# Graph convolution, two routed expert layers and adjacency-weighted tanh attention

A Trainium2 kernel in raw Bass, and a series of changes to it. Each change is traced through the code, then its result is given.

The kernel runs graph convolution, a first expert layer, attention, a second expert layer and a combine over 16 graphs of 512 nodes, with hand-placed counted semaphores as the only order between engines inside a phase. In the attention phase, `project` computes the projected rows, which go to `xp`, and their transpose, which goes to `xpth` and `xptl`, split into high and low float32r parts. `project_c` multiplies that transpose by the block-diagonal `cd` into `p_s[:, f, :]`, and `evac_c` on the scalar engine and `split_c` on the vector engine turn the result into `xcth` and `xctl`. For each of the 8 units of a graph, `scores` fills the four 2048-byte banks of `p_s`, one per head; the vector engine multiplies by `adj`, the scalar engine applies Tanh, and `values` accumulates into `p_o`. The vector engine clears `cd` and `member` at the start and counts the clears on `init`.

## The inputs

The reference program's inputs, by name, type and shape:

~~~text
x: float32 [16, 512, 256]
adj: float32 [16, 512, 512]
L0_gnn_W1: float32 [256, 256]
L0_gnn_b1: float32 [256]
L0_gnn_W2: float32 [256, 256]
L0_gnn_b2: float32 [256]
L0_gnn_W3: float32 [256, 256]
L0_gnn_b3: float32 [256]
L0_ffn_Wr: float32 [8, 256]
L0_ffn_br: float32 [8]
L0_ffn_W1: float32 [8, 256, 512]
L0_ffn_b1: float32 [8, 512]
L0_ffn_W2: float32 [8, 512, 256]
L0_ffn_b2: float32 [8, 256]
L1_gnn_Wp: float32 [8, 256, 32]
L1_gnn_bp: float32 [8, 32]
L1_gnn_C: float32 [8, 32, 32]
L1_ffn_gate_w: float32 [64, 256]
L1_ffn_w1: float32 [64, 256, 128]
L1_ffn_w3: float32 [64, 256, 128]
L1_ffn_w2: float32 [64, 128, 256]
L1_ffn_sw1: float32 [256, 256]
L1_ffn_sw3: float32 [256, 256]
L1_ffn_sw2: float32 [256, 256]
~~~

## The kernel

This version passes the check below. Parts that the changes do not touch are left out, as marked.

~~~python
from contextlib import ExitStack
import numpy as np
import concourse.bass as bass
from concourse import mybir
F32 = mybir.dt.float32
F32R = mybir.dt.float32r
BF16 = mybir.dt.bfloat16
I32 = mybir.dt.int32
U32 = mybir.dt.uint32
ALU = mybir.AluOpType
ACT = mybir.ActivationFunctionType
AX = mybir.AxisListType.X
P = 128
B, N, D = 16, 512, 256
T = N // P
TB = T // 2
KD = D // P
TOK = B * N
E0, H0 = 8, 512
KH0 = H0 // P
BLK = 512
REGION = TOK + BLK
SPARE = E0 * REGION
NBLK = 2 * TOK // BLK + E0
NTHR = TOK // BLK
PAIRS = 2 * TOK // P
HEADS, DH = 8, 32
GRP = 2
HG = HEADS // GRP
E1, H1, CAP = 64, 128, 512
HS = 256
KHS = HS // P
ROUTE_SCALE = 2.5
SKIP = float(1 << 20)
EPS = 1e-5
C_ID, C_TRI, C_ONE, C_IOTA, C_THR, C_BLK, C_END = np.cumsum([0, P, P, P, E1, NTHR, NBLK])
# ... lines 37 to 47 left out
def build(nc, a, out):
    with ExitStack() as whole:
        def sb(ctx, name, shape, dt=F32):
            return ctx.enter_context(nc.sbuf_tensor(name, shape, dt))
# ... lines 52 to 65 left out
        moe0_in = nc.dram_tensor("moe0_in", [SPARE + BLK, D], F32).ap()
        moe0_out = nc.dram_tensor("moe0_out", [NBLK * BLK, D], F32).ap()
        moe1_in = nc.dram_tensor("moe1_in", [E1 * CAP, D], F32).ap()
        moe1_out = nc.dram_tensor("moe1_out", [E1 * CAP, D], F32).ap()
# ... lines 70 to 77 left out
def own_wait(eng, mark):
    eng.sem_inc(mark, 1)
def exact(pe, out, lhs, rhs, start, stop):
    (lh, ll), (rh, rl) = lhs, rhs
    pe.matmul(out, lh, rh, start=start, stop=False)
    pe.matmul(out, lh, rl, start=False, stop=False)
    return pe.matmul(out, ll, rh, start=False, stop=stop)
def low_part(dve, low, whole, high):
    return dve.tensor_tensor(low, whole, high.bitcast(F32), ALU.subtract)
def transposes(pe, dst, src, ident, ready):
# ... lines 88 to 111 left out
def gcn_phase(nc, a, m, sb):
    x, adj, ident = m["x"], m["adj"], m["ident"]
    with ExitStack() as ctx:
        def sem(name):
            return ctx.enter_context(nc.semaphore("a_" + name))
        mark_dve, mark_pool, mark_sp = sem("mark_dve"), sem("mark_pool"), sem("mark_sp")
        def psum(name, shape):
            return ctx.enter_context(nc.psum_tensor("a_" + name, shape, F32))
# ... lines 120 to 172 left out
        ROUTE_STEPS = 12
        block = ctx.enter_context(nc.Block())
        @block.sync
        def _(sp):
            def load_x(b, h):
                sp.dma_start(x[:, bass.ds(b * T, T), :], a["x"][:, bass.ds(b * T, T), :]).then_inc(s_x[h], 16)
            load_x(0, 0)
            sp.dma_start(m["consts"][:], a["consts"]).then_inc(s_const, 16)
            for dst, name in ((w[:, 0], "w1"), (w[:, 1], "w2"), (w[:, 2], "w3"), (bias[:, 0, :], "b1"),
                              (bias[:, 1, :], "b2"), (wr[:], "wr")):
                sp.dma_start(dst, a[name]).then_inc(s_w, 16)
            sp.dma_start(bias3[:], a["b3"].partition_broadcast(P)).then_inc(s_w, 16)
            sp.dma_start(br[:], a["br"].partition_broadcast(P)).then_inc(s_w, 16)
            sp.wait_ge(init_pool, 2)
            zero_rows = m["moe1_in"].rearrange("(i p t) d -> i p (t d)", p=P, t=T)
            def graph(q, h, first, last):
                b = 2 * q + h
                if not (first or (h == 1 and isinstance(q, int) and q == 0)):
                    sp.wait_ge(adj_lo, 2 * (b - 1))
                sp.dma_start(adj[:, h], a["adj"][b]).then_inc(s_in[h], 16)
                if not first:
                    load_x(b, h)
                for i in range(E1 // B):
                    sp.dma_start(zero_rows[b * (E1 // B) + i], zeros[:]).then_inc(s_zero, 16)
            pairs(sp, B, graph)
            sp.dma_start(m["moe0_in"][SPARE:SPARE + BLK, :].rearrange("(p t) d -> p (t d)", p=P),
                         zeros[:]).then_inc(s_zero, 16)
            sp.wait_ge(s_zero, 16 * (E1 + 1))
# ... lines 201 to 217 left out
            def graph(q, h, first, last):
                b = 2 * q + h
                if not last:
                    scale1(b + 1)
                pool.wait_ge(xn1_ready, b + 1)
                if first:
                    pool.wait_ge(s_w, 16 * 8)
                for t in range(T):
                    ins = pool.tensor_tensor(x[:, b * T + t, :], x[:, b * T + t, :], bias3[:], ALU.add)
                ins.then_inc(biased, 1)
                pool.wait_ge(ln2_step, 2 * b + 2)
                norm_scale(pool, mv2, m["half"], rs2, ln2_rs, 2 * b, mark_pool)
                if not first:
                    scatter(q - 1 + h, 1 - h)
# ... lines 232 to 291 left out
            def graph(q, h, first, last):
                b = 2 * q + h
                support(b, 0)
                pe.wait_ge(adj_lo, 2 * b + 2)
                if not first:
                    pe.wait_ge(x1_ready, TB * b)
                aggregate(b, 0, h)
                if not first:
                    pe.wait_ge(xn2_ready, b)
                    transposes(pe, p_tr, xn2[:, 1 - h], ident, tr2_done)
                support(b, 1)
                if not first:
                    route_logits(b - 1)
                aggregate(b, 1, h)
                support(b, 2)
                if not last:
                    transpose_in(b + 1, 1 - h)
                aggregate_out(b, h)
                if not first:
                    route_counts(b - 1)
# ... lines 312 to 322 left out
        def _(act):
            def evac_in(b):
                act.wait_ge(tr1_done, b + 1)
                act.activation(fh[:], p_tr[:], ACT.Copy).then_inc(in_hi, 1)
            def split_adj(q, h, part):
                if part == 0:
                    act.wait_ge(s_in[h], 16 * (q + 1))
                rows = slice(part * TB, (part + 1) * TB)
                act.activation(adjh[:, h, rows, :], adj[:, h, rows, :], ACT.Copy).then_inc(adj_hi, 1)
            def evac_support(b, layer):
                for c in range(TB):
# ... lines 334 to 343 left out
            def evac_router(b):
                act.wait_ge(tr2_done, b + 1)
                act.activation(xt2[:], p_tr[:], ACT.Copy).then_inc(xt2_ready, 1)
            def exps(b):
                act.wait_ge(lg_ready, b + 1)
                act.activation(ex[:], lg[:], ACT.Exp).then_inc(ex_ready, 1)
            def graph(q, h, first, last):
                b = 2 * q + h
                evac_support(b, 0)
                if not last:
                    split_adj(q + h, 1 - h, 0)
                evac_layer(b, 0)
                if not first:
                    evac_router(b - 1)
                evac_support(b, 1)
                if not last:
                    split_adj(q + h, 1 - h, 1)
                evac_layer(b, 1)
                evac_support(b, 2)
                if not last:
                    evac_in(b + 1)
                if not first:
                    exps(b - 1)
            act.wait_ge(s_w, 16 * 8)
            act.activation(wh[:], w[:], ACT.Copy).then_inc(w_hi, 1)
            split_adj(0, 0, 0)
            split_adj(0, 0, 1)
# ... lines 371 to 375 left out
        def _(dve):
# ... lines 377 to 393 left out
            def split_in(b):
                dve.wait_ge(in_hi, b + 1)
                low_part(dve, fl[:], p_tr[:], fh[:]).then_inc(in_lo, 1)
            def split_adj(b, h, part):
                dve.wait_ge(adj_hi, 2 * b + part + 1)
                rows = slice(part * TB, (part + 1) * TB)
                low_part(dve, adjl[:, h, rows, :], adj[:, h, rows, :], adjh[:, h, rows, :]).then_inc(adj_lo, 1)
            def split_support(b, layer):
                for c in range(TB):
                    dve.wait_ge(sup_hi, 3 * TB * b + TB * layer + c + 1)
                    two = slice(2 * c, 2 * c + 2)
                    low_part(dve, supl[:, two, :], p_sup[:, two, :], suph[:, two, :]).then_inc(sup_lo, 1)
            def split_layer(b, layer):
                for f in range(KD):
                    dve.wait_ge(feat_ready, 4 * b + 2 * layer + f + 1)
                    low_part(dve, fl[:, f, :], feat[:, f, :], fh[:, f, :]).then_inc(feat_lo, 1)
            def residual_stats(q, h):
                b = 2 * q + h
# ... lines 412 to 480 left out
            def graph(q, h, first, last):
                b = 2 * q + h
                split_support(b, 0)
                if not last:
                    norm1_stats(q + h, 1 - h)
                split_layer(b, 0)
                if not last:
                    split_adj(b + 1, 1 - h, 0)
                split_support(b, 1)
                if not last:
                    norm1_apply(b + 1)
                split_layer(b, 1)
                if not last:
                    split_adj(b + 1, 1 - h, 1)
                split_support(b, 2)
                if not last:
                    split_in(b + 1)
                if not first:
                    route_choose(b - 1)
                residual_stats(q, h)
                if not first:
                    route_rows(q - 1 + h, 1 - h)
                norm2_apply(q, h)
            norm1_stats(0, 0)
            norm1_apply(0)
            dve.wait_ge(w_hi, 1)
            low_part(dve, wl[:], w[:], wh[:]).then_inc(w_lo, 1)
            split_adj(0, 0, 0)
            split_adj(0, 0, 1)
# ... lines 510 to 513 left out
def count_before(pe, m, count, member, done):
    pe.matmul(count[:], m["tri"][:], member[:], start=True, stop=False, skip_group_check=True)
    for t in range(T):
        mm = pe.matmul(count[:, t + 1:T + 1, :], m["ones"][:],
                       member[:, t:t + 1, :].broadcast_to([P, T - t, member.shape[2]]),
                       start=False, stop=(t == T - 1), skip_group_check=True)
    mm.then_inc(done, 1)
def moe0_phase(nc, a, m, sb):
    ident = m["ident"]
    with ExitStack() as ctx:
        def sem(name):
            return ctx.enter_context(nc.semaphore("b_" + name))
        mark_dve, mark_pool, mark_sp = sem("mark_dve"), sem("mark_pool"), sem("mark_sp")
        def psum(name, shape):
            return ctx.enter_context(nc.psum_tensor("b_" + name, shape, F32))
# ... lines 529 to 565 left out
        def _(pool):
            pool.memset(zeros[:], 0.0).then_inc(zeroed, 1)
        @block.vector
        def _(dve):
# ... lines 570 to 619 left out
            def split_in(j):
                dve.wait_ge(xh_ready, j + 1)
                low_part(dve, xl[:], p_tr[:], xh[:]).then_inc(xl_ready, 1)
                dve.wait_ge(w1h_ready, j + 1)
                low_part(dve, w1l[:], w1[:], w1h[:]).then_inc(w1l_ready, 1)
            def one(q, h, first, last):
                j = 2 * q + h
                dve.wait_ge(w2h_ready, j + 1)
                low_part(dve, w2l[:], w2[:], w2h[:]).then_inc(w2l_ready, 1)
                for c in range(KH0):
                    dve.wait_ge(ht_ready, KH0 * j + c + 1)
                    low_part(dve, hl[:, c, :], ht[:, c, :], hh[:, c, :]).then_inc(hl_ready, 1)
                if not last:
                    split_in(j + 1)
                if not (isinstance(q, int) and q == 0):
                    dve.wait_ge(s_out[h], 16 * q)
                dve.wait_ge(s_bias[h], 32 * (q + 1))
# ... lines 637 to 643 left out
        def _(sp):
# ... lines 645 to 663 left out
            def one(q, h, first, last):
                j = 2 * q + h
                if not last:
# ... lines 667 to 676 left out
                    load(w2[:], a["moe0_w2"], e, w2_in)
                if not (last or (h == 0 and isinstance(q, int) and q == NBLK // 2 - 1)):
                    sp.wait_ge(tr_done, j + 1)
                    own_wait(sp, mark_sp)
# ... lines 681 to 697 left out
        def _(pe):
            def turn(q, h):
                pe.wait_ge(s_rows[h], 16 * (q + 1))
                transposes(pe, p_tr, xin[:, h], ident, tr_done)
            def one(q, h, first, last):
                j = 2 * q + h
                pe.wait_ge(xl_ready, j + 1)
                pe.wait_ge(w1l_ready, j + 1)
                for c in range(KH0):
                    for k in range(KD):
                        col = slice(k * H0 + c * P, k * H0 + (c + 1) * P)
                        mm = exact(pe, p_h[:, c, :], (w1h[:, col], w1l[:, col]), (xh[:, k, :], xl[:, k, :]),
                                   k == 0, k == KD - 1)
                    mm.then_inc(h_done, 1)
                if not last:
                    turn(q + h, 1 - h)
                pe.wait_ge(w2l_ready, j + 1)
                for t in range(T):
                    tok = slice(t * P, (t + 1) * P)
                    if not first and t % 2 == 0:
                        pe.wait_ge(y_ready, TB * (j - 1) + t // 2 + 1)
                    for c in range(KH0):
                        if t == 0:
                            pe.wait_ge(hl_ready, KH0 * j + c + 1)
                        col = slice(c * D, (c + 1) * D)
                        mm = exact(pe, p_y[:, t, :], (hh[:, c, tok], hl[:, c, tok]), (w2h[:, col], w2l[:, col]),
                                   c == 0, c == KH0 - 1)
                    if t % 2:
                        mm.then_inc(y_done, 1)
            turn(0, 0)
            pairs(pe, NBLK, one)
        @block.scalar
        def _(act):
            def split_in(j):
                act.wait_ge(tr_done, j + 1)
                act.activation(xh[:], p_tr[:], ACT.Copy).then_inc(xh_ready, 1)
                act.wait_ge(w1_in, 16 * (j + 1))
                act.activation(w1h[:], w1[:], ACT.Copy).then_inc(w1h_ready, 1)
            def one(q, h, first, last):
                j = 2 * q + h
                act.wait_ge(w2_in, 16 * (j + 1))
                if not first:
                    act.wait_ge(y_done, TB * j)
                act.activation(w2h[:], w2[:], ACT.Copy).then_inc(w2h_ready, 1)
                act.wait_ge(s_bias[h], 32 * (q + 1))
                for c in range(KH0):
                    act.wait_ge(h_done, KH0 * j + c + 1)
                    act.activation(hh[:, c, :], p_h[:, c, :], ACT.Gelu, bias=b1[:, h, c:c + 1]).then_inc(hh_ready, 1)
                    act.activation(ht[:, c, :], p_h[:, c, :], ACT.Gelu, bias=b1[:, h, c:c + 1]).then_inc(ht_ready, 1)
                if not last:
                    split_in(j + 1)
            split_in(0)
            pairs(act, NBLK, one)
def attention_phase(nc, a, m, sb):
    x, adj, ident = m["x"], m["adj"], m["ident"]
    with ExitStack() as ctx:
        def sem(name):
            return ctx.enter_context(nc.semaphore("c_" + name))
        mark_dve, mark_pool, mark_sp = sem("mark_dve"), sem("mark_pool"), sem("mark_sp")
        def psum(name, shape):
            return ctx.enter_context(nc.psum_tensor("c_" + name, shape, F32))
        wp = sb(ctx, "c_wp", [P, KD, D])
        bpc = sb(ctx, "c_bpc", [P, GRP])
        bpr = sb(ctx, "c_bpr", [P, D])
        cd = sb(ctx, "c_cd", [P, GRP, P])
        cdh, cdl = sb(ctx, "c_cdh", [P, GRP, P], F32R), sb(ctx, "c_cdl", [P, GRP, P], F32R)
        wg = sb(ctx, "c_wg", [P, KD, E1])
        ws1, ws3 = sb(ctx, "c_ws1", [P, KD, HS]), sb(ctx, "c_ws3", [P, KD, HS])
        ws2 = sb(ctx, "c_ws2", [P, KHS, D])
        g = sb(ctx, "c_g", [P, 2 * T, D])
        grow = sb(ctx, "c_grow", [P, 2 * T], U32)
        ggate = sb(ctx, "c_ggate", [P, 2 * T])
        xn = sb(ctx, "c_xn", [P, T, D])
        xn3 = sb(ctx, "c_xn3", [P, 2, T, D])
        xt = sb(ctx, "c_xt", [P, KD, N])
        xt3 = sb(ctx, "c_xt3", [P, KD, N])
        st1, mv1, rs1 = sb(ctx, "c_st1", [P, T, 6]), sb(ctx, "c_mv1", [P, T, 2]), sb(ctx, "c_rs1", [P, T])
        st3, mv3, rs3 = sb(ctx, "c_st3", [P, T, 6]), sb(ctx, "c_mv3", [P, T, 2]), sb(ctx, "c_rs3", [P, T])
        xp = sb(ctx, "c_xp", [P, T, D])
        xpth, xptl = sb(ctx, "c_xpth", [P, GRP, N], F32R), sb(ctx, "c_xptl", [P, GRP, N], F32R)
        xcth, xctl = sb(ctx, "c_xcth", [P, GRP, N], F32R), sb(ctx, "c_xctl", [P, GRP, N], F32R)
        att = sb(ctx, "c_att", [P, 2, HG, N])
        ot = sb(ctx, "c_ot", [P, GRP, N])
        sh = sb(ctx, "c_sh", [P, KHS, N])
        sg = sb(ctx, "c_sg", [P, T, E1])
        top = sb(ctx, "c_top", [P, T, 8])
        idx = sb(ctx, "c_idx", [P, T, 8], U32)
        idf = sb(ctx, "c_idf", [P, 2, T])
        oh = sb(ctx, "c_oh", [P, 2, T, E1])
        member = sb(ctx, "c_member", [P, T + 1, E1], BF16)
        pos = sb(ctx, "c_pos", [P, T, E1])
        own = sb(ctx, "c_own", [P, 2, T, E1])
        ownpos = sb(ctx, "c_ownpos", [P, 2, T])
        fits = sb(ctx, "c_fits", [P, 2, T])
        inside = sb(ctx, "c_inside", [P, 2, T])
        srow = sb(ctx, "c_srow", [P, 2, T])
        gsum = sb(ctx, "c_gsum", [P, 2, T])
        gk = sb(ctx, "c_gk", [P, 2, T])
        rows = sb(ctx, "c_rows", [P, 2, 2, T], U32)
        p_s = psum("p_s", [P, HG, N])
        p_o = psum("p_o", [P, GRP, N])
        p_w = psum("p_w", [P, 2, 512])
        p_w_tok = p_w[:].rearrange("p a (c d) -> p (a c) d", d=D)
        p_s_tok = p_s[:, 0:2, :].rearrange("p a (c d) -> p (a c) d", d=D)
        logit = p_w[:, 0, 0:T * E1].rearrange("p (t e) -> p t e", t=T)
        count = p_w[:, 1, 0:(T + 1) * E1].rearrange("p (t e) -> p t e", t=T + 1)
        s_w, s_in, init = sem("w"), [sem("in0"), sem("in1")], sem("init")
        grow_ready, gathered, x2_step = sem("grow"), sem("gathered"), sem("x2_step")
        ln1_step, ln1_rs, xn_ready = sem("ln1_step"), sem("ln1_rs"), sem("xn_ready")
# ... lines 807 to 810 left out
        cd_hi, cd_lo = sem("cd_hi"), sem("cd_lo")
        xct_done, xct_hi, xct_lo = sem("xct_done"), sem("xct_hi"), sem("xct_lo")
        s_done, prod_ready, att_ready, av_done = sem("s_done"), sem("prod_ready"), sem("att_ready"), sem("av_done")
        ot_ready, back_done, x3_ready = sem("ot_ready"), sem("back_done"), sem("x3_ready")
        log_done, sg_ready, sg_step = sem("log_done"), sem("sg_ready"), sem("sg_step")
# ... lines 816 to 819 left out
        UNITS = GRP * T
        NW = 8 + HEADS
        ROUTE_STEPS = 17
        block = ctx.enter_context(nc.Block())
        @block.sync
        def _(sp):
            for dst, name in ((wp[:], "wp"), (bpc[:], "bpc"), (wg[:], "wg"), (ws1[:], "ws1"),
                              (ws3[:], "ws3"), (ws2[:], "ws2")):
                sp.dma_start(dst, a[name]).then_inc(s_w, 16)
            sp.dma_start(bpr[:], a["bp"].partition_broadcast(P)).then_inc(s_w, 16)
            sp.wait_ge(init, 1)
            for i in range(HEADS):
                r = DH * (i % HG)
                sp.dma_start(cd[r:r + DH, i // HG, r:r + DH], a["ct"][i]).then_inc(s_w, 16)
            def graph(q, h, first, last):
                b = 2 * q + h
                if not (isinstance(q, int) and q == 0):
                    sp.wait_ge(prod_ready, 2 * UNITS * (b - 1))
                sp.dma_start(adj[:, h], a["adj"][b]).then_inc(s_in[h], 16)
            pairs(sp, B, graph)
        @block.gpsimd
        def _(pool):
# ... lines 842 to 851 left out
            def graph(q, h, first, last):
                b = 2 * q + h
                if not (last or (isinstance(q, int) and q == B // 2 - 1)):
                    gather(b + 2)
                if not last:
                    scale1(b + 1)
                pool.wait_ge(ln3_step, 2 * b + 2)
                norm_scale(pool, mv3, m["half"], rs3, ln3_rs, 2 * b, mark_pool)
                pool.wait_ge(rows_ready, b + 1)
                own_wait(pool, mark_pool)
                for k in range(2):
                    for t in range(T):
                        pool.indirect_dma_start(
                            out=m["moe1_in"], out_offset=bass.IndirectOffsetOnAxis(ap=rows[:, h, k, t:t + 1], axis=0),
                            in_=xn3[:, h, t, :], in_offset=None, bounds_check=E1 * CAP - 1, oob_is_err=False)\
                            .then_inc(scattered[h], 16)
            gather(0)
            scale1(0)
            gather(1)
            pairs(pool, B, graph)
            for h in range(2):
                pool.wait_ge(scattered[h], 16 * 2 * T * (B // 2))
        @block.tensor
        def _(pe):
            pe.wait_ge(s_w, 16 * (7 + HEADS))
            pe.wait_ge(init, 2)
            pe.wait_ge(cd_lo, 1)
            def project(b):
                pe.wait_ge(xn_ready, b + 1)
                transposes(pe, p_s[:, 0:2, :], xn, ident, tr_done)
                pe.wait_ge(xt_ready, b + 1)
                for t in range(T):
                    for k in range(KD):
                        mm = pe.matmul(p_s_tok[:, t, :], xt[:, k, t * P:(t + 1) * P], wp[:, k, :],
                                       start=(k == 0), stop=(k == KD - 1))
                    if t % 2:
                        mm.then_inc(xp_done, 1)
                for f in range(GRP):
                    for k in range(KD):
                        mm = pe.matmul(p_s[:, 2 + f, :], wp[:, k, f * P:(f + 1) * P], xt[:, k, :],
                                       start=(k == 0), stop=(k == KD - 1))
                    mm.then_inc(xpt_done, 1)
            def project_c(b):
                pe.wait_ge(xp_ready, TB * b + TB)
                for f in range(GRP):
                    pe.wait_ge(xpt_lo, GRP * b + f + 1)
                    exact(pe, p_s[:, f, :], (cdh[:, f, :], cdl[:, f, :]), (xpth[:, f, :], xptl[:, f, :]), True, True)\
                        .then_inc(xct_done, 1)
            def graph(q, h, first, last):
                b = 2 * q + h
                pe.wait_ge(xct_lo, GRP * b + GRP)
                def scores(u):
                    f, t = u // T, u % T
                    tok = slice(t * P, (t + 1) * P)
                    for c in range(2):
                        if u > 0:
                            pe.wait_ge(prod_ready, 2 * (UNITS * b + u - 1) + c + 1)
                        for n, (left, right) in enumerate(((xpth, xcth), (xpth, xctl), (xptl, xcth))):
                            for i in (2 * c, 2 * c + 1):
                                r = slice(DH * i, DH * i + DH)
                                mm = pe.matmul(p_s[:, i, :], left[r, f, tok], right[r, f, :],
                                               start=(n == 0), stop=(n == 2))
                        mm.then_inc(s_done, 1)
                def values(u):
                    f, t = u // T, u % T
                    pe.wait_ge(att_ready, 2 * (UNITS * b + u) + 2)
                    for i in range(HG):
                        c = DH * (HG * f + i)
                        mm = pe.matmul(p_o[DH * i:DH * i + DH, f, :], xp[:, t, c:c + DH], att[:, u % 2, i, :],
                                       start=(t == 0), stop=(t == T - 1))
                    mm.then_inc(av_done, 1)
                scores(0)
                for u in range(1, UNITS):
                    scores(u)
                    values(u - 1)
                values(UNITS - 1)
                if not first:
                    pe.wait_ge(x4_ready, TB * b)
                for f in range(GRP):
                    pe.wait_ge(ot_ready, GRP * b + f + 1)
                    for t in range(T):
                        mm = pe.transpose(p_w_tok[:, t, f * P:(f + 1) * P], ot[:, f, t * P:(t + 1) * P], ident)
                mm.then_inc(back_done, 1)
                if not last:
# ... lines 936 to 946 left out
                for c in range(KHS):
                    for k in range(KD):
                        pe.matmul(p_s[:, 2 + c, :], ws1[:, k, c * P:(c + 1) * P], xt3[:, k, :],
                                  start=(k == 0), stop=(k == KD - 1))
                    for k in range(KD):
                        mm = pe.matmul(p_o[:, c, :], ws3[:, k, c * P:(c + 1) * P], xt3[:, k, :],
                                       start=(k == 0), stop=(k == KD - 1))
                    mm.then_inc(up_done, 1)
                pe.wait_ge(member_ready, b + 1)
                count_before(pe, m, count, member, count_done)
                pe.wait_ge(sg_step, ROUTE_STEPS * b + 8)
                for t in range(T):
                    for c in range(KHS):
                        if t == 0:
                            pe.wait_ge(hs_ready, KHS * b + c + 1)
                        mm = pe.matmul(p_w_tok[:, t, :], sh[:, c, t * P:(t + 1) * P], ws2[:, c, :],
                                       start=(c == 0), stop=(c == KHS - 1))
                    if t % 2:
                        mm.then_inc(down_done, 1)
            project(0)
            project_c(0)
            pairs(pe, B, graph)
        @block.scalar
        def _(act):
            act.wait_ge(s_w, 16 * (7 + HEADS))
            act.wait_ge(init, 2)
            act.activation(cdh[:], cd[:], ACT.Copy).then_inc(cd_hi, 1)
            def evac_in(b):
                act.wait_ge(tr_done, b + 1)
                act.activation(xt[:], p_s[:, 0:2, :], ACT.Copy).then_inc(xt_ready, 1)
                for f in range(GRP):
                    act.wait_ge(xpt_done, GRP * b + f + 1)
                    act.activation(xpth[:, f, :], p_s[:, 2 + f, :], ACT.Identity, bias=bpc[:, f:f + 1])\
                       .then_inc(xpt_hi, 1)
            def evac_c(b, f):
                act.wait_ge(xct_done, GRP * b + f + 1)
                act.activation(xcth[:, f, :], p_s[:, f, :], ACT.Copy).then_inc(xct_hi, 1)
            def graph(q, h, first, last):
                b = 2 * q + h
                for u in range(UNITS):
                    for i in range(2):
                        n = 2 * (UNITS * b + u) + i + 1
                        act.wait_ge(prod_ready, n)
                        part = att[:, u % 2, 2 * i:2 * i + 2, :]
                        act.activation(part, part, ACT.Tanh).then_inc(att_ready, 1)
                act.wait_ge(av_done, UNITS * b + UNITS)
                for f in range(GRP):
                    act.activation(ot[:, f, :], p_o[:, f, :], ACT.Relu).then_inc(ot_ready, 1)
                if not last:
                    evac_in(b + 1)
                act.wait_ge(tr3_done, b + 1)
                act.activation(xt3[:], p_w[:], ACT.Copy).then_inc(xt3_ready, 1)
                if not last:
                    evac_c(b + 1, 0)
                act.wait_ge(log_done, b + 1)
                act.activation(sg[:], logit, ACT.Exp, scale=-1.0).then_inc(sg_ready, 1)
                for c in range(KHS):
                    act.wait_ge(up_done, KHS * b + c + 1)
                    act.activation(sh[:, c, :], p_s[:, 2 + c, :], ACT.Silu).then_inc(sh_ready, 1)
                if not last:
                    evac_c(b + 1, 1)
            evac_in(0)
            evac_c(0, 0)
            evac_c(0, 1)
            pairs(act, B, graph)
        @block.vector
        def _(dve):
            def fetch(b):
                dve.tensor_copy(ggate[:], m["gate0"][:, bass.ds(b * 2 * T, 2 * T)])
                dve.tensor_copy(grow[:], m["rows0"][:, bass.ds(b * 2 * T, 2 * T)]).then_inc(grow_ready, 1)
            fetch(0)
            dve.memset(cd[:], 0.0).then_inc(init, 1)
            dve.memset(member[:], 0.0).then_inc(init, 1)
            dve.wait_ge(s_w, 16 * (7 + HEADS))
            def add_moe0(b, fetch_next):
                dve.wait_ge(gathered, 16 * 2 * T * (b + 1))
                dve.wait_ge(grow_ready, b + 1)
                for k in range(2):
                    for t in range(T):
                        if k == 1:
                            dve.wait_ge(x2_step, 2 * T * b + t + 1)
                        dve.scalar_tensor_tensor(out=x[:, b * T + t, :], in0=g[:, k * T + t, :],
                                                 scalar=ggate[:, k * T + t:k * T + t + 1],
                                                 in1=x[:, b * T + t, :], op0=ALU.mult, op1=ALU.add)\
                           .then_inc(x2_step, 1)
                dve.wait_ge(x2_step, 2 * T * (b + 1))
                if fetch_next:
                    fetch(b + 1)
            def norm1_apply(b):
                dve.wait_ge(ln1_rs, 2 * b + 2)
                norm_apply(dve, x, b, mv1, rs1, xn, xn_ready)
            def evac_projection(b):
                for c in range(TB):
                    dve.wait_ge(xp_done, TB * b + c + 1)
                    dve.tensor_tensor(xp[:, 2 * c:2 * c + 2, :], p_s_tok[:, 2 * c:2 * c + 2, :],
                                      bpr[:].unsqueeze(1).broadcast_to([P, 2, D]), ALU.add).then_inc(xp_ready, 1)
            def split_projection(b):
                for f in range(GRP):
                    dve.wait_ge(xpt_hi, GRP * b + f + 1)
                    dve.scalar_tensor_tensor(out=xptl[:, f, :], in0=p_s[:, 2 + f, :], scalar=bpc[:, f:f + 1],
                                             in1=xpth[:, f, :].bitcast(F32), op0=ALU.add, op1=ALU.subtract)\
                       .then_inc(xpt_lo, 1)
            def split_c(b, f):
                dve.wait_ge(xct_hi, GRP * b + f + 1)
                low_part(dve, xctl[:, f, :], p_s[:, f, :], xcth[:, f, :]).then_inc(xct_lo, 1)
            dve.wait_ge(cd_hi, 1)
            low_part(dve, cdl[:], cd[:], cdh[:]).then_inc(cd_lo, 1)
            add_moe0(0, True)
            norm_stats(dve, x, 0, st1, mv1, ln1_step, 0, mark_dve)
            norm1_apply(0)
            evac_projection(0)
            split_projection(0)
            split_c(0, 0)
            split_c(0, 1)
            def graph(q, h, first, last):
                b = 2 * q + h
                dve.wait_ge(s_in[h], 16 * (q + 1))
                for u in range(UNITS):
                    t = u % T
                    if u >= 2:
                        dve.wait_ge(av_done, UNITS * b + u - 1)
                    for i in range(2):
                        dve.wait_ge(s_done, 2 * (UNITS * b + u) + i + 1)
                        ins = dve.tensor_tensor(att[:, u % 2, 2 * i:2 * i + 2, :], p_s[:, 2 * i:2 * i + 2, :],
                                                adj[:, h, t, :].unsqueeze(1).broadcast_to([P, 2, N]), ALU.mult)
                        ins.then_inc(prod_ready, 1)
                    if u == 1 and not last:
                        add_moe0(b + 1, not (isinstance(q, int) and q == B // 2 - 1))
                    if u == 3 and not last:
                        norm_stats(dve, x, b + 1, st1, mv1, ln1_step, 2 * (b + 1), mark_dve)
                    if u == 5 and not last:
                        norm1_apply(b + 1)
                dve.wait_ge(back_done, b + 1)
                xb = x[:, bass.ds(b * T, T), :]
                dve.tensor_tensor(xb, xb, p_w_tok, ALU.add).then_inc(x3_ready, 1)
                dve.wait_ge(x3_ready, b + 1)
                if not (isinstance(q, int) and q == 0):
                    dve.wait_ge(scattered[h], 16 * 2 * T * q)
                norm_stats(dve, x, b, st3, mv3, ln3_step, 2 * b, mark_dve)
# ... lines 1086 to 1160 left out
def moe1_phase(nc, a, m, sb):
    ident = m["ident"]
    with ExitStack() as ctx:
        def sem(name):
            return ctx.enter_context(nc.semaphore("d_" + name))
        mark_dve, mark_pool, mark_sp = sem("mark_dve"), sem("mark_pool"), sem("mark_sp")
        def psum(name, shape):
            return ctx.enter_context(nc.psum_tensor("d_" + name, shape, F32))
# ... lines 1169 to 1188 left out
        rows_out = m["moe1_out"].rearrange("(e p t) d -> e p (t d)", p=P, t=T)
        up, dn = slice(0, W2_1), slice(W2_1, W_END1)
        def at_start(q):
            return isinstance(q, int) and q == 0
        block = ctx.enter_context(nc.Block())
        @block.sync
        def _(sp):
# ... lines 1196 to 1205 left out
            def one(q, h, first, last):
                e = 2 * q + h
                if not (isinstance(q, int) and q == E1 // 2 - 1):
                    sp.wait_ge(tr_done, e + 1)
                    load_rows(q + 1, h)
# ... lines 1211 to 1229 left out
        def _(pe):
# ... lines 1231 to 1233 left out
            def down(q, h):
# ... lines 1235 to 1237 left out
                for t in range(T):
                    tok = slice(t * P, (t + 1) * P)
                    if not (at_start(q) and h == 0) and t % 2 == 0:
                        pe.wait_ge(y_ready, TB * (e - 1) + t // 2 + 1)
                    mm = exact(pe, p_y[:, t, :], (hh[:, h, tok], hl[:, h, tok]), (wh[:, h, dn], wl[:, h, dn]),
                               True, True)
                    if t % 2:
                        mm.then_inc(y_done, 1)
            def one(q, h, first, last):
# ... lines 1247 to 1250 left out
                pe.wait_ge(upl_ready, e + 1)
                for i, start in enumerate((W1_1, W3_1)):
                    for k in range(KD):
                        col = slice(start + k * H1, start + (k + 1) * H1)
                        mm = exact(pe, p_h[:, h, i, :], (wh[:, h, col], wl[:, h, col]),
                                   (xh[:, h, k, :], xl[:, h, k, :]), k == 0, k == KD - 1)
                    mm.then_inc(up_done, 1)
# ... lines 1258 to 1263 left out
        def _(act):
            def split_in(q, h):
                e = 2 * q + h
                act.wait_ge(tr_done, e + 1)
                act.activation(xh[:, h], p_tr[:], ACT.Copy).then_inc(xh_ready, 1)
                act.wait_ge(s_up[h], 16 * (q + 1))
                act.activation(wh[:, h, up], w[:, h, up], ACT.Copy).then_inc(uph_ready, 1)
            def one(q, h, first, last):
                e = 2 * q + h
                if not last:
                    split_in(q + h, 1 - h)
                if not at_start(q):
                    act.wait_ge(y_done, TB * (e - 1))
                act.wait_ge(s_down[h], 16 * (q + 1))
                act.activation(wh[:, h, dn], w[:, h, dn], ACT.Copy).then_inc(downh_ready, 1)
                act.wait_ge(up_done, 2 * e + 1)
                act.activation(gate[:], p_h[:, h, 0, :], ACT.Silu).then_inc(gate_ready, 1)
                act.wait_ge(ht_ready, e + 1)
                act.activation(hh[:, h, :], ht[:, h], ACT.Copy).then_inc(hh_ready, 1)
            split_in(0, 0)
            pairs(act, E1, one)
        @block.gpsimd
        def _(pool):
            def split_up(q, h):
                pool.wait_ge(uph_ready, 2 * q + h + 1)
                own_wait(pool, mark_pool)
                low_part(pool, wl[:, h, up], w[:, h, up], wh[:, h, up]).then_inc(upl_ready, 1)
            def one(q, h, first, last):
                if not last:
                    split_up(q + h, 1 - h)
                pool.wait_ge(downh_ready, 2 * q + h + 1)
                own_wait(pool, mark_pool)
                low_part(pool, wl[:, h, dn], w[:, h, dn], wh[:, h, dn]).then_inc(downl_ready, 1)
            split_up(0, 0)
            pairs(pool, E1, one)
        @block.vector
        def _(dve):
            def split_rows(q, h):
                dve.wait_ge(xh_ready, 2 * q + h + 1)
                low_part(dve, xl[:, h], p_tr[:], xh[:, h]).then_inc(xl_ready, 1)
            def result(q, h, c):
                e = 2 * q + h
                dve.wait_ge(y_done, TB * e + c + 1)
                dve.tensor_copy(y[:, h, 2 * c:2 * c + 2, :], p_y[:, 2 * c:2 * c + 2, :]).then_inc(y_ready, 1)
            def one(q, h, first, last):
                e = 2 * q + h
                if not last:
                    split_rows(q + h, 1 - h)
                dve.wait_ge(gate_ready, e + 1)
                dve.wait_ge(up_done, 2 * e + 2)
                dve.tensor_tensor(ht[:, h], gate[:], p_h[:, h, 1, :], ALU.mult).then_inc(ht_ready, 1)
                if not first:
                    if not at_start(q):
                        dve.wait_ge(s_out[1 - h], 16 * (q - 1 + h) + 1)
                    result(q - 1 + h, 1 - h, 0)
                dve.wait_ge(hh_ready, e + 1)
                low_part(dve, hl[:, h, :], ht[:, h], hh[:, h, :]).then_inc(hl_ready, 1)
                if not first:
                    result(q - 1 + h, 1 - h, 1)
            split_rows(0, 0)
            pairs(dve, E1, one)
            dve.wait_ge(s_out[1], 16 * (E1 // 2 - 1) + 1)
            for c in range(TB):
                result(E1 // 2 - 1, 1, c)
def combine_phase(nc, a, m, sb, out):
    x = m["x"]
    with ExitStack() as ctx:
        def sem(name):
            return ctx.enter_context(nc.semaphore("e_" + name))
# ... lines 1333 to 1340 left out
        def _(pool):
            def graph(q, h, first, last):
                b = 2 * q + h
                pool.wait_ge(grow_ready, b + 1)
                own_wait(pool, mark_pool)
                for i in range(2 * T):
                    pool.indirect_dma_start(
                        out=g[:, h, i, :], out_offset=None, in_=m["moe1_out"],
                        in_offset=bass.IndirectOffsetOnAxis(ap=grow[:, h, i:i + 1], axis=0)).then_inc(gathered[h], 16)
            pairs(pool, B, graph)
        @block.vector
        def _(dve):
            def fetch(q, h):
                b = 2 * q + h
                dve.tensor_copy(ggate[:, h, :], m["gate1"][:, bass.ds(b * 2 * T, 2 * T)])
                dve.tensor_copy(grow[:, h, :], m["rows1"][:, bass.ds(b * 2 * T, 2 * T)]).then_inc(grow_ready, 1)
            fetch(0, 0)
            def graph(q, h, first, last):
                b = 2 * q + h
                if not last:
                    fetch(q + h, 1 - h)
                dve.wait_ge(grow_ready, b + 1)
                dve.wait_ge(gathered[h], 16 * 2 * T * (q + 1))
                for k in range(2):
                    for t in range(T):
                        if k == 1:
                            dve.wait_ge(step, 2 * T * b + t + 1)
                        dve.scalar_tensor_tensor(out=x[:, b * T + t, :], in0=g[:, h, k * T + t, :],
                                                 scalar=ggate[:, h, k * T + t:k * T + t + 1],
                                                 in1=x[:, b * T + t, :], op0=ALU.mult, op1=ALU.add)\
                           .then_inc(step, 1)
                dve.wait_ge(step, 2 * T * (b + 1))
            pairs(dve, B, graph)
        @block.sync
        def _(sp):
            def graph(q, h, first, last):
                b = 2 * q + h
                sp.wait_ge(step, 2 * T * (b + 1))
                sp.dma_start(out[:, bass.ds(b * T, T), :], x[:, bass.ds(b * T, T), :]).then_inc(s_out, 16)
            pairs(sp, B, graph)
            sp.wait_ge(s_out, 16 * B)
def by_rows(w, k):
    return np.ascontiguousarray(w.reshape(k, P, -1).transpose(1, 0, 2))
def kernel(x, adj, L0_gnn_W1, L0_gnn_b1, L0_gnn_W2, L0_gnn_b2, L0_gnn_W3, L0_gnn_b3, L0_ffn_Wr, L0_ffn_br,
# ... lines 1385 to 1416 left out
    a = {k: nc.dram_tensor(f"in_{k}", v.shape, mybir.dt.from_np(v.dtype), kind="ExternalInput").ap()
         for k, v in ins.items()}
    out = nc.dram_tensor("out_x", (P, B * T, D), F32, kind="ExternalOutput").ap()
# ... lines 1420 to 1423 left out
~~~

## The check

Each version is built for the chip and then run in the instruction-level simulator with its race detector on. The run must end, and the outputs must be finite and agree with the reference within bounds. A version can fail by a data race (a PSUM bank conflict among them), a semaphore race, a deadlock, NaN or inf, wrong values, a read of memory that it has not written, or a refusal by the build. The simulator fills memory that was never written with NaN and refuses most reads of bytes that still belong to an earlier tile.

## Change 1, to the kernel above

~~~diff
--- before.py
+++ after.py
@@ -775,7 +775,7 @@
         st3, mv3, rs3 = sb(ctx, "c_st3", [P, T, 6]), sb(ctx, "c_mv3", [P, T, 2]), sb(ctx, "c_rs3", [P, T])
         xp = sb(ctx, "c_xp", [P, T, D])
         xpth, xptl = sb(ctx, "c_xpth", [P, GRP, N], F32R), sb(ctx, "c_xptl", [P, GRP, N], F32R)
-        xcth, xctl = sb(ctx, "c_xcth", [P, GRP, N], F32R), sb(ctx, "c_xctl", [P, GRP, N], F32R)
+        xcth, xctl = sb(ctx, "c_xcth", [P, HEADS, N], F32R), sb(ctx, "c_xctl", [P, HEADS, N], F32R)
         att = sb(ctx, "c_att", [P, 2, HG, N])
         ot = sb(ctx, "c_ot", [P, GRP, N])
         sh = sb(ctx, "c_sh", [P, KHS, N])
@@ -874,7 +874,7 @@
         @block.tensor
         def _(pe):
             pe.wait_ge(s_w, 16 * (7 + HEADS))
-            pe.wait_ge(init, 2)
+            pe.wait_ge(init, 4)
             pe.wait_ge(cd_lo, 1)
             def project(b):
                 pe.wait_ge(xn_ready, b + 1)
@@ -899,19 +899,17 @@
                         .then_inc(xct_done, 1)
             def graph(q, h, first, last):
                 b = 2 * q + h
-                pe.wait_ge(xct_lo, GRP * b + GRP)
+                pe.wait_ge(xct_lo, HEADS * b + HEADS)
                 def scores(u):
                     f, t = u // T, u % T
-                    tok = slice(t * P, (t + 1) * P)
-                    for c in range(2):
-                        if u > 0:
-                            pe.wait_ge(prod_ready, 2 * (UNITS * b + u - 1) + c + 1)
-                        for n, (left, right) in enumerate(((xpth, xcth), (xpth, xctl), (xptl, xcth))):
-                            for i in (2 * c, 2 * c + 1):
-                                r = slice(DH * i, DH * i + DH)
-                                mm = pe.matmul(p_s[:, i, :], left[r, f, tok], right[r, f, :],
-                                               start=(n == 0), stop=(n == 2))
-                        mm.then_inc(s_done, 1)
+                    for i in range(HG):
+                        if u > 0 and i % 2 == 0:
+                            pe.wait_ge(prod_ready, 2 * (UNITS * b + u - 1) + i // 2 + 1)
+                        tok, head = slice(t * P, (t + 1) * P), HG * f + i
+                        mm = exact(pe, p_s[:, i, :], (xpth[:, f, tok], xptl[:, f, tok]),
+                                   (xcth[:, head, :], xctl[:, head, :]), True, True)
+                        if i % 2:
+                            mm.then_inc(s_done, 1)
                 def values(u):
                     f, t = u // T, u % T
                     pe.wait_ge(att_ready, 2 * (UNITS * b + u) + 2)
@@ -969,7 +967,7 @@
         @block.scalar
         def _(act):
             act.wait_ge(s_w, 16 * (7 + HEADS))
-            act.wait_ge(init, 2)
+            act.wait_ge(init, 4)
             act.activation(cdh[:], cd[:], ACT.Copy).then_inc(cd_hi, 1)
             def evac_in(b):
                 act.wait_ge(tr_done, b + 1)
@@ -980,7 +978,9 @@
                        .then_inc(xpt_hi, 1)
             def evac_c(b, f):
                 act.wait_ge(xct_done, GRP * b + f + 1)
-                act.activation(xcth[:, f, :], p_s[:, f, :], ACT.Copy).then_inc(xct_hi, 1)
+                for i in range(HG):
+                    r = slice(DH * i, DH * i + DH)
+                    act.activation(xcth[r, HG * f + i, :], p_s[r, f, :], ACT.Copy).then_inc(xct_hi, 1)
             def graph(q, h, first, last):
                 b = 2 * q + h
                 for u in range(UNITS):
@@ -1016,6 +1016,8 @@
                 dve.tensor_copy(grow[:], m["rows0"][:, bass.ds(b * 2 * T, 2 * T)]).then_inc(grow_ready, 1)
             fetch(0)
             dve.memset(cd[:], 0.0).then_inc(init, 1)
+            dve.memset(xcth[:].bitcast(F32), 0.0).then_inc(init, 1)
+            dve.memset(xctl[:].bitcast(F32), 0.0).then_inc(init, 1)
             dve.memset(member[:], 0.0).then_inc(init, 1)
             dve.wait_ge(s_w, 16 * (7 + HEADS))
             def add_moe0(b, fetch_next):
@@ -1047,8 +1049,10 @@
                                              in1=xpth[:, f, :].bitcast(F32), op0=ALU.add, op1=ALU.subtract)\
                        .then_inc(xpt_lo, 1)
             def split_c(b, f):
-                dve.wait_ge(xct_hi, GRP * b + f + 1)
-                low_part(dve, xctl[:, f, :], p_s[:, f, :], xcth[:, f, :]).then_inc(xct_lo, 1)
+                for i in range(HG):
+                    r = slice(DH * i, DH * i + DH)
+                    dve.wait_ge(xct_hi, HEADS * b + HG * f + i + 1)
+                    low_part(dve, xctl[r, HG * f + i, :], p_s[r, f, :], xcth[r, HG * f + i, :]).then_inc(xct_lo, 1)
             dve.wait_ge(cd_hi, 1)
             low_part(dve, cdl[:], cd[:], cdh[:]).then_inc(cd_lo, 1)
             add_moe0(0, True)
~~~

The change gives xcth and xctl one zero-padded slot per head, fills each slot's 32 rows in evac_c and split_c, and makes scores contract all 128 partitions through exact. Two things are to be checked: whether every row of xcth and xctl outside a head's own 32 is zero when scores reads it, and whether the xct_hi and xct_lo increments match the counts that split_c and graph await.

`dve.memset(xcth[:].bitcast(F32), 0.0)` and its twin for `xctl` clear all 128 rows of all 8 slots. With `cd` and `member` they give `init` four increments, all issued before the vector engine's first wait, so both waits for 4 are met and the first copy into `xcth` follows both clears. `evac_c` and `split_c` then write only rows `r`, the 32 from `DH * i`, of slot `HG * f + i`, the same rows in every graph. The other 96 rows keep their zeros, so the 128-row product equals the head's own 32-row product.

`evac_c` adds 4 to `xct_hi` per `f` and 8 per graph; head `HG * f + i` is increment `HEADS * b + HG * f + i + 1`, which is what `split_c` awaits. `split_c` adds 8 to `xct_lo` per graph, and `graph` awaits 8b + 8, so `scores` overwrites banks 0 and 1 of `p_s` after all eight reads. While the vector engine reads quadrant i of a bank, the scalar engine is on a later quadrant or bank, and different quadrants may overlap. `s_done` still gets two increments per unit.

Verdict: it passes the check.

Result: the version passed the check.

## Change 2, on top of change 1

~~~diff
--- before.py
+++ after.py
@@ -967,7 +967,7 @@
         @block.scalar
         def _(act):
             act.wait_ge(s_w, 16 * (7 + HEADS))
-            act.wait_ge(init, 4)
+            act.wait_ge(init, 2)
             act.activation(cdh[:], cd[:], ACT.Copy).then_inc(cd_hi, 1)
             def evac_in(b):
                 act.wait_ge(tr_done, b + 1)
~~~

The change lowers the scalar engine's opening wait on init from 4 to 2, leaving the four memsets and their order in the vector block as they were. Two things are to be checked: whether the memset of xcth is complete before evac_c first writes xcth, and whether everything the scalar engine touches from xctl and member is ordered by some other wait.

The scalar engine first writes `xcth` in `evac_c(0, 0)`, behind `act.wait_ge(xct_done, GRP * b + f + 1)`, which is 1 there. `xct_done` is raised by `project_c` on the tensor engine, whose opening waits still include `pe.wait_ge(init, 4)`. Four increments exist, one for each memset of `cd`, `xcth`, `xctl` and `member`, so the value 4 means that all four are finished. The chain `init` at 4, `xct_done` at 1, first copy therefore puts the clear of `xcth` ahead of the write. The block's first instruction after its opening waits, the copy of `cd` to `cdh`, needs the first memset and the transfers into `cd`; `init` at 2 includes the former, and `s_w` at 240 counts all 15 transfers.

The scalar block's operands are `cd`, `cdh`, `xt`, `xpth`, `xcth`, `att`, `ot`, `xt3`, `sg`, `sh`, the bias `bpc` and PSUM. `xctl` is written by `split_c` on the vector engine and read by `scores`; `member` is read by `count_before` on the tensor engine, behind its own wait for 4. The lower wait leaves both buffers ordered.

Verdict: it passes the check.

Result: the version passed the check.

## Change 3, on top of change 1

~~~diff
--- before.py
+++ after.py
@@ -874,7 +874,7 @@
         @block.tensor
         def _(pe):
             pe.wait_ge(s_w, 16 * (7 + HEADS))
-            pe.wait_ge(init, 4)
+            pe.wait_ge(init, 2)
             pe.wait_ge(cd_lo, 1)
             def project(b):
                 pe.wait_ge(xn_ready, b + 1)
~~~

The change lowers the tensor engine's opening wait on init from 4 to 2, while the vector engine still increments init after each of its four memsets. Two things are to be checked: whether the zeros in xctl are ordered before the matmuls of scores that read them, and whether the memset of member is ordered before count_before reads it.

The memsets raise `init` in the order `cd`, `xcth`, `xctl`, `member`, so the value 2 says nothing about the last two. The tensor engine's next line is `pe.wait_ge(cd_lo, 1)`. `cd_lo` is raised by `low_part(dve, cdl[:], cd[:], cdh[:])`, which stands behind `dve.wait_ge(cd_hi, 1)`, and `cd_hi` is raised by the scalar engine's copy into `cdh`, which stands behind `act.wait_ge(init, 4)`. So `init` at 4 precedes `cd_hi`, that precedes `cd_lo`, and that precedes every matmul of the phase. The zeros of `xctl` are in place before `scores`, which also awaits `xct_lo` at 8b + 8 for the 32 rows that `split_c` fills per head.

The memset of `member` is the fourth increment and lies on the same chain. `count_before` reads all T + 1 = 5 slots of `member` after that opening, and behind `pe.wait_ge(member_ready, b + 1)` besides.

The chain also comes to an end. The four memsets precede the vector engine's first wait, the sync engine needs only `init` at 1 to finish its 15 transfers, and the scalar engine needs nothing more for `cd_hi`.

Verdict: it passes the check.

Result: the version passed the check.

## Change 4, to the kernel above

~~~diff
--- before.py
+++ after.py
@@ -1016,6 +1016,8 @@
                 dve.tensor_copy(grow[:], m["rows0"][:, bass.ds(b * 2 * T, 2 * T)]).then_inc(grow_ready, 1)
             fetch(0)
             dve.memset(cd[:], 0.0).then_inc(init, 1)
+            dve.memset(xcth[:].bitcast(F32), 0.0).then_inc(init, 1)
+            dve.memset(xctl[:].bitcast(F32), 0.0).then_inc(init, 1)
             dve.memset(member[:], 0.0).then_inc(init, 1)
             dve.wait_ge(s_w, 16 * (7 + HEADS))
             def add_moe0(b, fetch_next):
~~~

The change adds vector-engine memsets of xcth and xctl, each incrementing init, between those of cd and member, and leaves every wait on init unchanged. Two things are to be checked: whether the memset of member is ordered before count_before reads it on the tensor engine, and whether the memsets of xcth and xctl are complete before evac_c and split_c write those buffers.

The four memsets raise `init` to 1 for `cd`, 2 for `xcth`, 3 for `xctl` and 4 for `member`, so `pe.wait_ge(init, 2)` no longer includes `member`. The next line, `pe.wait_ge(cd_lo, 1)`, does. `cd_lo` is raised on completion of `low_part(dve, cdl[:], cd[:], cdh[:])`, which follows the memset of `member` in the vector queue, with the waits on `s_w` and `cd_hi` between them. The Trainium skill's PSUM page states that the VectorE queue is strict FIFO, so the clear of `member` is ahead of `cd_lo` and of every matmul, `count_before` included. `sp.wait_ge(init, 1)` still means `cd`, whose memset comes first.

`evac_c` writes `xcth` behind `act.wait_ge(init, 2)`, whose second increment is the memset of `xcth`, and behind `xct_done`, which the tensor engine raises after `cd_lo`. `split_c` writes `xctl` from the same vector queue as its memset and behind `xct_hi`, raised after `xct_done`, so the clear of `xctl` is over too. `evac_c` and `split_c` fill both `f` slots on all 128 rows, so the added zeros are overwritten before `scores` reads, and the values stay as they were.

Verdict: it passes the check.

Result: the version passed the check.

## Change 5, on top of change 1

~~~diff
--- before.py
+++ after.py
@@ -1049,10 +1049,8 @@
                                              in1=xpth[:, f, :].bitcast(F32), op0=ALU.add, op1=ALU.subtract)\
                        .then_inc(xpt_lo, 1)
             def split_c(b, f):
-                for i in range(HG):
-                    r = slice(DH * i, DH * i + DH)
-                    dve.wait_ge(xct_hi, HEADS * b + HG * f + i + 1)
-                    low_part(dve, xctl[r, HG * f + i, :], p_s[r, f, :], xcth[r, HG * f + i, :]).then_inc(xct_lo, 1)
+                dve.wait_ge(xct_hi, GRP * b + f + 1)
+                low_part(dve, xctl[:, f, :], p_s[:, f, :], xcth[:, f, :]).then_inc(xct_lo, 1)
             dve.wait_ge(cd_hi, 1)
             low_part(dve, cdl[:], cd[:], cdh[:]).then_inc(cd_lo, 1)
             add_moe0(0, True)
~~~

The change makes split_c issue one full-partition low_part per f into xctl[:, f, :], with one wait on xct_hi and one increment of xct_lo, in place of four per-head ones. Two things are to be checked: whether xctl[:, head, :] holds the low part of each head that scores reads, and whether xct_lo reaches the HEADS * b + HEADS that the tensor engine awaits.

`evac_c` still puts each head in its own slot, so `xcth[:, 0, :]` holds head 0 in rows 0 to 31 and zeros elsewhere. `split_c` now subtracts that slot from the whole of `p_s[:, 0, :]`, which leaves 96 rows of `xctl[:, 0, :]` with full values where zeros belong, and slots 2 to 7 are never filled. The low parts are wrong.

`xct_lo` rises once per `f`, 2 per graph, against `HEADS * b + HEADS` = 8 for b = 0. The tensor engine would stay parked in its first `graph`, and the vector engine behind it on `s_done`.

A race comes before both. `split_c(0, 0)` waits for `xct_hi` at 1, which the copy for i = 0 alone supplies. Its `low_part` then reads bank 0 on all 128 partitions, while the copy for i = 1 reads `p_s[32:64, 0, :]`, and no wait separates them. The Trainium skill's PSUM page counts two reads by ScalarE and VectorE in one bank and quadrant as a collision. This is the first call of `split_c`, ahead of the vector engine's `graph` work and of any comparison.

Verdict: it fails with a data race.

Result: the version failed with a data race.

~~~text
PsumBankConflict: PSUM bank conflict (core 0): DVE READ(c_p_s) and the earlier Activation READ(c_p_s) both use PSUM bank 0, partitions 32-63, and nothing orders them: the earlier instruction is Activation instruction #751 and engine DVE is only synchronized with Activation instructions through #750. Two engines may not access one 2048-byte PSUM bank within the same 32-partition quadrant at the same time, reads included and whether or not their bytes overlap (here partitions 32-63 on Activation and 0-127 on DVE): the bank is one single-ported RAM per partition and the hardware does not arbitrate. On trn2 the NEFF runs to completion and NRT reports TRAINIUM_NC_ERROR_TYPE_PSUM_COLLISION (NRT_EXEC_COMPLETED_WITH_ERR, code 1004), a colliding read can return corrupted data and a colliding Activation or DVE write is mostly dropped; measured for every pairing of a PE write, an Activation read or write and a DVE read or write in one block, clean across quadrants and across banks. Order the two with a semaphore wait, or put them on different banks. (neuron-cc's scheduler fences such pairs, in a pass concourse does not run; Tile serializes the accesses to each PSUM bank.)
[cut]
~~~
